# A change to a kernel

A Trainium2 kernel in raw Bass. Each change is traced through the code before it is run; then its result is given, and at the end why.

## The inputs

From the reference program:

~~~python
kernel_name = 'mk_flamingo_gated_d2_seqx_r8_b286d2'
~~~

The reference program's inputs, by name, type and shape:

~~~text
x: float32 [4, 256, 128]
ctx_512: float32 [4, 512, 64]
g_xattn: float32 [2]
g_ffn: float32 [2]
L0_xattn_Wk: float32 [128, 128]
L0_xattn_bk: float32 [128]
L0_xattn_Wq: float32 [128, 128]
L0_xattn_bq: float32 [128]
L0_xattn_Wv: float32 [128, 128]
L0_xattn_bv: float32 [128]
L0_xattn_Wck: float32 [64, 128]
L0_xattn_bck: float32 [128]
L0_xattn_Wcq: float32 [128, 128]
L0_xattn_bcq: float32 [128]
L0_xattn_Wcv: float32 [64, 128]
L0_xattn_bcv: float32 [128]
L0_xattn_Wp: float32 [128, 128]
L0_xattn_bp: float32 [128]
L0_ffn_gate_w: float32 [8, 128]
L0_ffn_wi_gate: float32 [8, 512, 128]
L0_ffn_wi_up: float32 [8, 512, 128]
L0_ffn_wo: float32 [8, 128, 512]
L1_xattn_Wq: float32 [128, 128]
L1_xattn_bq: float32 [128]
L1_xattn_Wk: float32 [64, 128]
L1_xattn_bk: float32 [128]
L1_xattn_Wv: float32 [64, 128]
L1_xattn_bv: float32 [128]
L1_ffn_Wg: float32 [8, 128]
L1_ffn_bg: float32 [8]
L1_ffn_w1: float32 [8, 256, 128]
L1_ffn_w2: float32 [8, 128, 128]
~~~

## The kernel

This version passes the check below. Parts that the changes do not touch are left out, as marked.

~~~python
from contextlib import ExitStack
import concourse.bass as bass
from concourse import mybir
F32 = mybir.dt.float32
BF16 = mybir.dt.bfloat16
U32 = mybir.dt.uint32
ALU = mybir.AluOpType
ACT = mybir.ActivationFunctionType
AX = mybir.AxisListType
P = 128
BANK = 512
EPS = 1e-5
CAPACITY_FACTOR = 1.25
NEG = -1.0e30
Q_PART = (0, 0, 0, 1, 1, 2)
K_PART = (0, 1, 2, 0, 1, 0)
B_Q, B_CQ, B_K = range(3)
def flamingo_gated_kernel(nc, a, out):
    B, S, D = a["x"].shape
    SC, DC = a["ctx_512"].shape[1:]
    H = 16
    HD = D // H
    SCALE = float(HD) ** -0.5
    NT = B * S // P
    QT = S // P
    NC = B * SC // P
    CT = SC // P
    TOK = B * S
    E = a["L0_ffn_gate_w"].shape[0]
    NF0 = a["L0_ffn_wi_gate"].shape[1] // P
    NF1 = a["L1_ffn_w1"].shape[1] // 2 // P
    CAPACITY = max(int(TOK / E * CAPACITY_FACTOR), 1)
    assert D == P and QT == 2 and CT == 4 and NF1 == 1 and NF0 == 4 and E == 8 and HD == 8
    PAIR, PAR = H // 2, 2
    NPROD = len(Q_PART)
    GROUP = 64 // HD
    M_ROW = NPROD
    QW = 2 * S
    KW = S + SC
    XW = QW + KW
    HA = HD + 1
    QUAD = 4
    ZW = 4 * (D + 1)
    NPT = 2 * 3 * QUAD
    P_BATCHES = 3
    S2_BANK, S2_RING = 4, 3
    ctx = ExitStack()
    with ctx:
        def sb(name, shape, dt=F32):
            return ctx.enter_context(nc.sbuf_tensor(name, shape, dt))
        def sem(name):
            return ctx.enter_context(nc.semaphore(name))
# ... lines 53 to 75 left out
        gw_t = sb("gw_t", [P, 2, E])
        ident = sb("ident", [P, P])
        ident_b = sb("ident_b", [P, P], BF16)
        mask_b = sb("mask_b", [P, P], BF16)
# ... lines 80 to 99 left out
        N_P_PARTS = P_BATCHES * 3 * XW // (2 * BANK)
        N_P_MORE = NPT - 2 * (2 * XW // BANK) - N_P_PARTS
# ... lines 102 to 129 left out
        def q_place(first, n):
            return qcat[:, :].rearrange("p a b n -> p (a b n)").bitcast(F32)[:, first:first + n]
        def k_place(slot, first, n):
            return kcat[:, slot].rearrange("p b n -> p (b n)").bitcast(F32)[:, first:first + n]
        EW = 3 * NF0 * P
        N_SPARE = 2
        assert KW * PAIR // 2 == 2 * EW
        SLOTS = 2 * CAPACITY
        NST = 3
        ST_ROWS = (P, P, SLOTS - 2 * P)
        assert 0 < ST_ROWS[2] <= P and SLOTS % 64 == 0
        ZROWS = E * SLOTS
        rows_in = nc.dram_tensor("rows_in", [ZROWS, D + 1], F32, kind="Internal").ap()
        rows_back = nc.dram_tensor("rows_back", [2 * TOK, D], F32, kind="Internal").ap()
# ... lines 144 to 156 left out
        def raw_f(e):
            return k_place(e // 2, e % 2 * EW, EW) if e < E - N_SPARE else raw1_f[:, (e - E + N_SPARE) * EW:(e - E + N_SPARE + 1) * EW]
        def w_t_f(e):
            return k_place(3, e * EW, EW) if e < 2 else raw_f(e - 2)
        raw = [raw_f(e).rearrange("p (m n d) -> p m n d", m=3, n=NF0) for e in range(E)]
        w_t = [w_t_f(e).rearrange("p (m f) -> p m f", m=3) for e in range(E)]
        hh = q_place(0, 2 * NF0 * SLOTS).rearrange("p (s f k) -> p s f k", s=2, f=NF0)
        hh1 = q_place(0, 2 * BANK).rearrange("p (s k) -> p s k", s=2)
        xs_t = p_more[:, 0:2 * SLOTS].rearrange("p (s k) -> p s k", s=2)
        AFTER_HH = 2 * NF0 * SLOTS
# ... lines 167 to 180 left out
        psum = ctx.enter_context(nc.psum_tensor("psum", [P, 8 * BANK], F32))
        def bank(i, n=1):
            return psum[:, i * BANK:(i + n) * BANK]
# ... lines 184 to 244 left out
        count_full = sem("count_full")
        raw_in = [sem(f"raw_in{e}") for e in range(E)]
        raw1_in = sem("raw1_in")
        tr_full = [sem(f"tr_full{i}") for i in range(2)]
        wt_in = [sem(f"wt_in{i}") for i in range(2)]
        gu_full = [sem(f"gu_full{i}") for i in range(2)]
        sg_in = [sem(f"sg_in{i}") for i in range(2)]
# ... lines 252 to 254 left out
        kv1_full = sem("kv1_full")
        kv1_act = sem("kv1_act")
        q1_full = sem("q1_full")
        q1_act = sem("q1_act")
# ... lines 259 to 268 left out
        def linker(eng, s):
            count = [0]
            def link(ins):
                count[0] += 1
                ins.then_inc(s, 1)
                eng.wait_ge(s, count[0])
            return link
# ... lines 276 to 279 left out
        N_FIRST = len(jobs) - 5
        for b in range(B):
            jobs += [("v", b), ("cv", b)]
        JOB_RING = (4, 5, 6)
        job_bank = [j % 8 if j < N_FIRST else JOB_RING[(j - N_FIRST) % len(JOB_RING)] for j in range(len(jobs))]
        N_TO_MIX = len(jobs) - N_FIRST
        def job_at(kind, index):
            return jobs.index((kind, index))
        def taken_count(j):
            return j + 1
        def wait_taken(eng, j):
            eng.wait_ge(job_act, taken_count(j))
        NPART = 2 * B
        PP = PAIR // 2
        def units_of(part):
            first = PP * (part % 2)
            u = [("cross", part, t, pair) for t in range(QT) for pair in range(first, first + PP)]
            u += [("late", part, 1, g) for g in range(first // 2, (first + PP) // 2)]
            return u + [("early", part, 0, first // 4)]
        TURN_LAG = 2
# ... lines 300 to 310 left out
        LEAD = N1 + 7
        def pass1_before(step):
            return min(len(pass1), LEAD + -(-step * (N1 + 1) // (3 * PP)))
        NHEAD = B * H
        def q_cols(kind):
            return kind * S
        def k_cols(kind):
            return kind * S
        NHT = TOK // BANK
        TPH = BANK // P
        EARLY = 3 * QT
        EARLY_AT = dict(rows=84, project=86, turn=92, router=94, count=98)
        def groups_of(i):
            return {0: ((0, 2), (2, 4), (4, 8)), 1: ((0, EARLY), (EARLY, 8))}.get(i, ((0, 4), (4, 8)))
        def expert_weights(e):
            return [a["L0_ffn_wi_gate"][e].rearrange("(n f) d -> f n d", f=P),
                    a["L0_ffn_wi_up"][e].rearrange("(n f) d -> f n d", f=P),
                    a["L0_ffn_wo"][e].rearrange("d (n f) -> d n f", f=P)]
        block = ctx.enter_context(nc.Block())
        O_BANK = 7
        TAKE_AT = 0
        N_ZERO = 2
        FAR = 1.0e6
        N_CONSTS = 13
        DOWN_AFTER = 1
        KV1_BANK = [2, 3, 4, 5] * 2
        N_IN_LATE = 11
        N_IN_WCK, N_IN_WQ, N_IN_W = 2, 6, 6
        UNITS1 = [(s, e) for s in range(NHT) for e in range(E)]
        CHOOSE_AFTER, WEIGH_AFTER = 2, 3
        HALF_AFTER = 1
        DN_BANK = [6, 7, 1, 0]
        def taken_after(i):
            return 0 if i < WEIGH_AFTER else min(i, 2 * (i - WEIGH_AFTER) + 1)
        LG_BANK = [2, 0]
        COUNT_BANK = [3, 7]
        def every(cat, b, r):
            return cat[r:P:GROUP, b]
        def lay_out_q(b):
            for r in range(NPROD):
                yield every(qcat, b, r), parts[:, b, Q_PART[r], 0:QW]
        def lay_out_k(b, first, end):
            for r in range(NPROD):
                yield every(kcat, b, r)[:, :, first:end], parts[:, b, K_PART[r], QW + first:QW + end]
        SPLIT_DVE = 2
        def wait_laid(eng, b):
            eng.wait_ge(cat_in[b], 16 * 2 * NPROD)
            if b == 0:
                eng.wait_ge(self_in, 16 * NPROD)
        NG = NHEAD // QUAD
        STEPS = 3 * QUAD // 2
        TURN_AT = 1
        ROUNDS_AT = ((), (0, 1), (2,), (3,), (4,), (5,))
# ... lines 364 to 371 left out
        def s2_bank(place):
            return bank(S2_BANK + place % S2_RING)
        def unit_of(head, part):
            return 6 * (head // 2) + 2 * part + head % 2
        @block.sync
        def _(sp):
# ... lines 378 to 384 left out
            def pad(b):
                for r in (M_ROW, M_ROW + 1):
                    sp.dma_start(every(kcat, b, r), ones_b[:, :]).then_inc(pad_in[b], 16)
                    sp.dma_start(every(qcat, b, r), zeros[:, 0:QW // 2].bitcast(BF16)).then_inc(pad_in[b], 16)
            def lay_out_batch(b):
                sp.wait_ge(parts_in, b + 1)
                for q, k in zip(lay_out_q(b), lay_out_k(b, 0, KW)):
                    for dst, src in (q, k):
                        sp.dma_start(dst, src).then_inc(cat_in[b], 16)
# ... lines 394 to 405 left out
            def load(dst, src):
                sp.dma_start(dst, src).then_inc(in_late, 16)
                count[0] += 1
            def load_late():
                load(w_p[:, :], a["L0_xattn_Wp"])
                load(b_p[:, :], a["L0_xattn_bp"].partition_broadcast(P))
                load(gw_rows[:, 0, :], a["L0_ffn_gate_w"])
                load(gw_rows[:, 1, :], a["L1_ffn_Wg"])
                load(b_g[:, :], a["L1_ffn_bg"].partition_broadcast(P))
                load(w1_q[:, :], a["L1_xattn_Wq"])
                load(b1_row[:, :], a["L1_xattn_bq"].unsqueeze(0))
                for w, n in ((w1_k, "k"), (w1_v, "v")):
                    load(w[0:DC, :], a["L1_xattn_W" + n])
                    load(w[DC:DC + 1, :], a["L1_xattn_b" + n].unsqueeze(0))
                assert count[0] == N_IN_LATE, count[0]
            def load_experts(b):
                if b < 3:
                    sp.wait_ge(s2_full, 3 * H * (b + 1))
                for e in (2 * b, 2 * b + 1):
                    for m, w in enumerate(expert_weights(e)):
                        sp.dma_start(raw[e][:, m, :, :], w).then_inc(raw_in[e], 16)
            pad(1)
            lay_out_batch(1)
# ... lines 429 to 463 left out
            raw1_of = [w1[0], w1[1], a["L1_ffn_w2"].rearrange("e d f -> d e f")]
            sp.wait_ge(tr_full[0], 3 * E)
            for m in range(3):
                sp.dma_start(raw1[:, :, m, :], raw1_of[m]).then_inc(raw1_in, 16)
# ... lines 468 to 480 left out
        def _(pool):
            link = linker(pool, pool_step)
            made = [0]
            def const(ins):
                made[0] += 1
                ins.then_inc(consts, 1)
                pool.wait_ge(consts, made[0])
            link(pool.memset(ident[:, :], 0.0))
            const(pool.affine_select(out=ident[:, :], in_=ident[:, :], pattern=[[-1, P]], compare_op=ALU.not_equal,
                                     fill=1.0, base=0, channel_multiplier=1))
            const(pool.memset(half_neg[:, :], -0.5))
            const(pool.memset(c_t[DC:DC + 1, 0:SC], 1.0))
            pool.memset(ones_b[:, :], 1.0).then_inc(zero_in, 1)
            def rstd_group(i, first, end):
                tiles = slice(first, end)
                pool.wait_ge(stats_in[i], end)
                link(pool.tensor_scalar(ln_rstd[:, tiles], ln_mv[:, tiles, 1], EPS, None, ALU.add))
                pool.tensor_tensor(ln_rstd[:, tiles], ln_rstd[:, tiles], half_neg[:, tiles],
                                   ALU.pow).then_inc(rstd_in[i], 1)
            def rstd(i):
                for first, end in groups_of(i):
                    rstd_group(i, first, end)
# ... lines 503 to 505 left out
            for first, end in groups_of(0)[1:]:
                rstd_group(0, first, end)
            const(pool.tensor_copy(ident_b[:, :], ident[:, :]))
            link(pool.memset(mask_b[:, :], 0.0))
            const(pool.affine_select(out=mask_b[:, :], in_=mask_b[:, :], pattern=[[-1, P]], compare_op=ALU.is_ge,
# ... lines 511 to 536 left out
            def normalise(n):
                pool.wait_ge(rec_in, n + 1)
                link(pool.tensor_tensor(o_n[:, n % 2].rearrange("p k h d -> p (k h) d"),
                                        o_sb[:, n % 2].rearrange("p k h d -> p (k h) d")[:, :, 0:HD],
                                        o_rec[:, n % 2].rearrange("p k h -> p (k h)").unsqueeze(2)
                                        .to_broadcast([P, 2 * QT * QUAD, HD]), ALU.mult))
                b, at = n // (H // QUAD), n % (H // QUAD) * QUAD * HD
                pool.tensor_tensor(y_sb[:, QT * b:QT * (b + 1), at:at + QUAD * HD],
                                   o_n[:, n % 2, 0:QT].rearrange("p t h d -> p t (h d)"),
                                   o_n[:, n % 2, QT:2 * QT].rearrange("p t h d -> p t (h d)"),
                                   ALU.add).then_inc(y_in, 1)
            def add_bias():
                pool.wait_ge(in_late, 16 * N_IN_LATE)
                pool.wait_ge(tanh_in, 1)
                link(pool.tensor_scalar(bp_g[:, :], b_p[:, :], tanh_g[:, 0:1], None, ALU.mult))
                pool.tensor_tensor(x1_sb[:, :, :], x_sb[:, :, :], bp_g[:, :].unsqueeze(1).to_broadcast([P, NT, D]),
                                   ALU.add).then_inc(xb_in, 1)
# ... lines 554 to 571 left out
            def put(t, k):
                pool.indirect_dma_start(out=rows_in[0:E * SLOTS, :],
                                        out_offset=bass.IndirectOffsetOnAxis(ap=put_at[:, k, t:t + 1], axis=0),
                                        in_=h_rows[:, t, :], in_offset=None, bounds_check=E * SLOTS - 1,
                                        oob_is_err=False).then_inc(put_out, 16)
            normalise(NG - 2)
            pool.wait_ge(zeroed, 16 * N_ZERO)
            pool.wait_ge(put_in, 1)
            for i in range(2 * EARLY):
                if i == 3:
                    normalise(NG - 1)
# ... lines 583 to 585 left out
            pool.wait_ge(put_in, 2)
            for t in range(EARLY, NT):
                for k in range(2):
                    put(t, k)
# ... lines 590 to 601 left out
        def _(act):
            link = linker(act, act_step)
            count = [0]
            def load(dst, src):
                act.dma_start(dst, src).then_inc(in_w, 16)
                count[0] += 1
# ... lines 608 to 613 left out
            def split_middle(b):
                act.wait_ge(rest_in, b + 1)
                act.activation(parts[:, b, 1, :], qk_r[:, b % 2, :], ACT.Copy).then_inc(mid_in, 1)
            for j, (kind, i) in enumerate(jobs):
                if j == job_at("k", 0) + 1:
# ... lines 619 to 633 left out
                if kind == "ct":
                    act.activation(c_t[0:DC, i * BANK:(i + 1) * BANK], src[0:DC, :], ACT.Copy).then_inc(job_act, 1)
                elif kind == "xt":
                    act.activation(h_t[:, i * S:(i + 1) * S], src[:, 0:S], ACT.Copy).then_inc(job_act, 1)
                elif kind == "bias":
                    act.activation(b_col[:, :], src[:, 0:3], ACT.Copy).then_inc(job_act, 1)
                elif kind == "q":
                    act.wait_ge(job_act, taken_count(job_at("bias", 0)))
# ... lines 642 to 647 left out
                elif kind == "v":
                    act.activation(v_aug[:, QT * i:QT * (i + 1), :, 0:HD],
                                   src[:, 0:QT * D].rearrange("p (t h d) -> p t h d", t=QT, h=H),
                                   ACT.Copy).then_inc(job_act, 1)
                elif kind == "cv":
                    act.activation(v_aug[:, NT + CT * i:NT + CT * (i + 1), :, 0:HD],
                                   src.rearrange("p (t h d) -> p t h d", t=CT, h=H), ACT.Copy).then_inc(job_act, 1)
                else:
                    act.activation(dst[:, QW + S:XW], src[:, :], ACT.Copy).then_inc(job_act, 1)
                    if i >= SPLIT_DVE:
                        act.wait_ge(job_act, taken_count(j))
                        act.activation(parts[:, i, 0, :], dst, ACT.Copy).then_inc(high_act, 1)
            act.wait_ge(in_w, 16 * N_IN_W)
            act.activation(tanh_g[:, :], gates[:, :], ACT.Tanh).then_inc(tanh_in, 1)
            def take_values(n):
                act.wait_ge(pv_done, n + 1)
                if n >= 1:
                    act.wait_ge(o_full, n)
                act.activation(ot_sb[:, :], bank(O_BANK), ACT.Copy).then_inc(ot_in, 1)
            act.wait_ge(parts_in, B)
            parts_under = {}
# ... lines 669 to 672 left out
            def take_sums(n):
                act.wait_ge(o_full, n + 1)
                if n >= 2:
                    act.wait_ge(y_in, n - 1)
                act.activation(o_sb[:, n % 2], s2_bank(ot_place[n]).rearrange("p (k h c) -> p k h c", k=2 * QT, h=QUAD)
                               [:, :, :, 0:HA], ACT.Copy).then_inc(p_in, 1)
            for u in range(3 * NHEAD):
                head, w = 2 * (u // 6) + u % 2, (S + P if u % 6 < 2 else BANK)
# ... lines 681 to 687 left out
                n, k = u // (3 * QUAD), u % (3 * QUAD)
                if k == TAKE_AT and n >= 2:
                    take_values(n - 2)
                if k == 2 * TURN_AT + 1 and n >= 2:
                    take_sums(n - 2)
            take_values(NG - 2)
            take_sums(NG - 2)
            take_values(NG - 1)
            take_sums(NG - 1)
            def take_ht(i):
                act.wait_ge(ht_full[i], 1)
                act.activation(h_t[:, 0:BANK], bank(0), ACT.Copy).then_inc(ht_act[i], 1)
            def weigh(layer):
                act.wait_ge(gap_in[layer], 2 - layer)
                act.activation(e_gap[:, :], gap[:, :], ACT.Exp).then_inc(e_gap_in[layer], 1)
            def take_weights(e, j):
                k = 3 * e + j
                act.wait_ge(tr_full[0], k + 1)
                if j == 0 and e >= 2:
                    act.wait_ge(tr_full[0], 3 * (e - 1))
                act.activation(w_t[e][:, j, :], bank(k % 2), ACT.Copy).then_inc(wt_in[0], 1)
            def routed_experts():
                def take_down(e):
                    act.wait_ge(dn_full[0], e + 1)
                    if e >= 2:
                        act.wait_ge(eo_out[e % 2], 48 * (e // 2))
                    act.activation(eo[:, e % 2, 0:2], bank(6)[:, 0:2 * D].rearrange("p (t d) -> p t d", t=2), ACT.Copy)
                    act.activation(eo[0:ST_ROWS[2], e % 2, 2], bank(6)[0:ST_ROWS[2], 2 * D:3 * D],
                                   ACT.Copy).then_inc(dn_taken[0], 1)
                for e in range(E):
                    for f in range(NF0):
                        i = NF0 * e + f
                        act.wait_ge(gu_full[0], i + 1)
                        if i >= 2:
                            act.wait_ge(hh_in[0], i - 1)
                        act.activation(sg[:, i % 2, 0:SLOTS], bank(2 + 2 * (i % 2))[:, 0:SLOTS],
                                       ACT.Silu).then_inc(sg_in[0], 1)
                        if f == DOWN_AFTER + 1 and e > 0:
                            take_down(e - 1)
                take_down(E - 1)
            def dense_experts():
                take_ht(3)
                act.activation(table[:, :], half_neg[:, 0:1], ACT.Silu)
                for i in range(len(UNITS1)):
                    act.wait_ge(gu_full[1], i + 1)
                    if i >= 2:
                        act.wait_ge(hh_in[1], i - 1)
                    act.activation(sg[:, i % 2, :], bank(2 + 2 * (i % 2)), ACT.Silu).then_inc(sg_in[1], 1)
                    if i == WEIGH_AFTER:
                        weigh(1)
            for j in range(3):
                take_weights(0, j)
            for j in range(2 * B):
                act.wait_ge(kv1_full, j + 1)
                src = bank(KV1_BANK[j])
                if j < B:
                    act.activation(k1_t[:, j * BANK:(j + 1) * BANK], src, ACT.Copy).then_inc(kv1_act, 1)
                else:
                    dst = v1[:, CT * (j - B):CT * (j - B + 1), :]
                    act.activation(dst, src.rearrange("p (t d) -> p t d", t=CT), ACT.Copy).then_inc(kv1_act, 1)
            for e in range(1, E):
                for j in range(3):
                    take_weights(e, j)
            weigh(0)
            routed_experts()
            act.activation(table[:, :], half_neg[:, 0:1], ACT.Exp)
            for e in range(E):
                act.wait_ge(tr_full[1], e + 1)
                act.activation(w1_t[:, e], bank(e % 2)[:, 0:3 * P].rearrange("p (m f) -> p m f", m=3),
                               ACT.Copy).then_inc(wt_in[1], 1)
            take_ht(2)
            for s in range(NHT):
                act.wait_ge(q1_full, s + 1)
                act.activation(q1_t[:, s, :], bank(4 + s), ACT.Identity,
                               bias=b1_col[:, :]).then_inc(q1_act, 1)
            for t in range(NT):
                act.wait_ge(nm1_in, t + 1)
                if t >= 2:
                    act.wait_ge(p1t_full, t - 1)
                act.activation(p1[:, t % 2, :], bank(t % 2), ACT.Exp, bias=s1_nmax[:, t:t + 1],
                               accum_out=s1_sum[:, t:t + 1]).then_inc(p1_in, 1)
            dense_experts()
        @block.vector
        def _(dve):
            link = linker(dve, dve_step)
            def permute(dst, src):
                dve.tensor_copy(dst.rearrange("k (par d pair) -> k par d pair", pair=PAIR, par=PAR),
                                src[:, :].rearrange("k (pair par d) -> k par d pair", pair=PAIR, par=PAR))\
                   .then_inc(perm_in, 1)
            def halves(s):
                return range(s * TPH, (s + 1) * TPH)
            def statistics(i, s, x):
                tiles = range(*groups_of(i)[s])
                for t in tiles:
                    ins = dve.bn_stats(ln_stats[:, t, :], x[:, t, :])
                link(ins)
                for t in tiles:
                    dve.bn_aggr(ln_mv[:, t, :], ln_stats[:, t, :]).then_inc(stats_in[i], 1)
            def normalise(i, s, x):
                dve.wait_ge(rstd_in[i], s + 1)
                for t in range(*groups_of(i)[s]):
                    dve.tensor_scalar(h_sb[:, t, :], x[:, t, :], ln_mv[:, t, 0:1], ln_rstd[:, t:t + 1],
                                      ALU.subtract, ALU.mult).then_inc(h_in[i], 1)
# ... lines 791 to 801 left out
            def split(b, first, end, last):
                cols = slice(first, end)
                link(dve.tensor_copy(parts[:, b, 0, cols], qk[:, b, cols]))
                ins = dve.tensor_tensor(qk_r[:, b, cols], qk[:, b, cols], parts[:, b, 0, cols], ALU.subtract)
                if last:
                    ins.then_inc(rest_in, 1)
                    dve.wait_ge(rest_in, b + 1)
                else:
                    link(ins)
                link(dve.tensor_copy(parts[:, b, 1, cols], qk_r[:, b, cols]))
                ins = dve.tensor_tensor(parts[:, b, 2, cols], qk_r[:, b, cols], parts[:, b, 1, cols], ALU.subtract)
                ins.then_inc(parts_in if last else early_in, 1)
# ... lines 814 to 825 left out
            def split_max(n):
                dve.wait_ge(s1_free, split_after[n] + 1)
                whole = nmax[:, n % 2].rearrange("p t r q k -> p (t r) (q k)")
                part = [nmax_p[:, n % 2, :, i, :] for i in range(3)]
                link(dve.tensor_copy(part[0], whole))
                link(dve.tensor_tensor(nmax_r[:, :, :], whole, part[0], ALU.subtract))
                link(dve.tensor_copy(part[1], nmax_r[:, :, :]))
                dve.tensor_tensor(part[2], nmax_r[:, :, :], part[1], ALU.subtract).then_inc(split_in, 1)
            def divide(n):
                dve.wait_ge(p_in, ot_place[n] + 1)
                dve.reciprocal(o_rec[:, n % 2].rearrange("p k h -> p (k h)"),
                               o_sb[:, n % 2].rearrange("p k h d -> p (k h) d")[:, :, HD]).then_inc(rec_in, 1)
# ... lines 838 to 867 left out
            def take_rows_turned(dst, full, taken, pieces):
                for n, (number, place, first, end) in enumerate(pieces):
                    dve.wait_ge(full, number)
                    dve.tensor_copy(dst[:, first * P:end * P], bank(place)[:, 0:(end - first) * P]).then_inc(taken, 1)
            def add_projected(number, place, first, end):
                rows = x1_sb[:, first:end, :].rearrange("p t d -> p (t d)")
                dve.wait_ge(proj_full, number)
                dve.scalar_tensor_tensor(out=rows, in0=bank(place)[:, 0:(end - first) * P], scalar=tanh_g[:, 0:1], in1=rows,
                                         op0=ALU.mult, op1=ALU.add).then_inc(x1_in, 1)
            def take_ht(i):
                dve.wait_ge(ht_full[i], 2)
                dve.tensor_copy(h_t[:, BANK:TOK], bank(1)).then_inc(ht_dve[i], 1)
            def choose(layer, group=0, first=0, end=NT):
# ... lines 881 to 898 left out
                if layer == 0:
                    dve.tensor_copy(pick_b[:, :, tiles, :], pick[:, :, tiles, :]).then_inc(pick_in, 1)
            def weigh(layer):
                dve.wait_ge(e_gap_in[layer], 1)
                link(dve.tensor_scalar(w_top[:, 1, :], e_gap[:, :], 1.0, None, ALU.add))
                link(dve.reciprocal(w_top[:, 0, :], w_top[:, 1, :]))
                link(dve.tensor_tensor(w_top[:, 1, :], w_top[:, 0, :], e_gap[:, :], ALU.mult))
            def combine():
                link(dve.tensor_tensor(pick[:, :, :, :].rearrange("p k t e -> p (k t) e"),
                                       pick[:, :, :, :].rearrange("p k t e -> p (k t) e"),
                                       w_top[:, :, :].rearrange("p k t -> p (k t)").unsqueeze(2)
                                       .to_broadcast([P, 2 * NT, E]), ALU.mult))
                link(dve.tensor_tensor(comb[:, :, :], pick[:, 0, :, :], pick[:, 1, :, :], ALU.add))
            def flat(x):
                return x[:, :, :].rearrange("p k t -> p (k t)")
            def route(group, first, end):
                n = end - first
                def of(x):
                    return x[:, :, first:end]
# ... lines 918 to 930 left out
            def weigh_routed():
                weigh(0)
                link(dve.tensor_tensor(flat(w_top), flat(w_top), flat(valid), ALU.mult))
                link(dve.tensor_scalar(flat(w_top), flat(w_top), tanh_g[:, 2:3], None, ALU.mult))
            def ways_back():
                for e in range(E):
                    dve.wait_ge(xs_in[e], 16 * 2)
                for rows, tiles in ((slice(0, P), slice(0, 2)), (slice(0, ST_ROWS[2]), slice(2, NST))):
                    number = xs[rows, :, tiles, D]
                    f, n = back_f[rows, :, tiles], tiles.stop - tiles.start
                    link(dve.tensor_scalar(f, number, 0.0, FAR, ALU.is_equal, ALU.mult))
                    link(dve.tensor_tensor(f, f, number, ALU.add))
                    link(dve.tensor_tensor(f, f, rank_off[rows, tiles].unsqueeze(1)
                                           .to_broadcast([rows.stop, E, n]), ALU.add))
                    dve.tensor_copy(back_at[rows, :, tiles], f).then_inc(back_in, 1)
            def routed_experts():
                def take_rows(e):
                    dve.wait_ge(xt_full, e + 1)
                    dve.tensor_copy(xs_t[:, e % 2, :], bank(7)[:, 0:SLOTS]).then_inc(xt_in, 1)
                take_rows(0)
                for e in range(E):
                    for f in range(NF0):
                        i = NF0 * e + f
                        dve.wait_ge(sg_in[0], i + 1)
                        if f == 0 and e >= 2:
                            dve.wait_ge(dn_full[0], e - 1)
                        dve.tensor_tensor(hh[:, e % 2, f, 0:SLOTS], bank(3 + 2 * (i % 2))[:, 0:SLOTS],
                                          sg[:, i % 2, 0:SLOTS], ALU.mult).then_inc(hh_in[0], 1)
                        if f == 2 and e + 1 < E:
                            take_rows(e + 1)
                    if e == 0:
                        ways_back()
                for s in range(NHT):
                    dve.wait_ge(got_in[s], 16 * 2)
                    for t in halves(s):
                        ins = dve.scalar_tensor_tensor(out=x_sb[:, t, :], in0=got[:, 0, t, :],
                                                       scalar=w_top[:, 0, t:t + 1], in1=x1_sb[:, t, :],
                                                       op0=ALU.mult, op1=ALU.add)
                    link(ins)
                    for t in halves(s):
                        ins = dve.scalar_tensor_tensor(out=x_sb[:, t, :], in0=got[:, 1, t, :],
                                                       scalar=w_top[:, 1, t:t + 1], in1=x_sb[:, t, :],
                                                       op0=ALU.mult, op1=ALU.add)
                    link(ins)
                    statistics(2, s, x_sb)
            def dense_experts():
                def take_down(n):
                    s, e = UNITS1[n]
                    dve.wait_ge(dn_full[1], n + 1)
                    if e > 0:
                        dve.wait_ge(dn_taken[1], n)
                    for t in range(TPH):
                        src, dst = bank(DN_BANK[n % 4])[:, t * P:(t + 1) * P], acc[:, s * TPH + t, :]
                        weight = comb[:, s * TPH + t, e:e + 1]
                        if e == 0:
                            ins = dve.tensor_scalar(dst, src, weight, None, ALU.mult)
                        else:
                            ins = dve.scalar_tensor_tensor(out=dst, in0=src, scalar=weight, in1=dst,
                                                           op0=ALU.mult, op1=ALU.add)
                    ins.then_inc(dn_taken[1], 1)
                    if e == E - 1:
                        dve.wait_ge(dn_taken[1], n + 1)
                        half = slice(s * TPH, (s + 1) * TPH)
                        whole = "p t d -> p (t d)"
                        dve.scalar_tensor_tensor(out=x_sb[:, half, :].rearrange(whole),
                                                 in0=acc[:, half, :].rearrange(whole), scalar=tanh_g[:, 3:4],
                                                 in1=x1_sb[:, half, :].rearrange(whole),
                                                 op0=ALU.mult, op1=ALU.add).then_inc(x4_in, 1)
                for i in range(len(UNITS1)):
# ... lines 1000 to 1010 left out
                    if i == WEIGH_AFTER:
                        weigh(1)
                        combine()
                    for n in range(taken_after(i - 1), taken_after(i)):
                        take_down(n)
                take_down(len(UNITS1) - 1)
            divide(NG - 5)
            take_rows_turned(y_t, yt_full, yt_in, ((1, 0, 0, 4), (2, 1, 4, EARLY)))
            divide(NG - 4)
            dve.wait_ge(xb_in, 1)
            add_projected(1, 2, 0, 4)
            add_projected(2, 3, 4, EARLY)
            dve.wait_ge(gw_full, 1)
            dve.tensor_copy(gw_t[:, :, :], bank(3)[:, 2 * P:2 * P + 2 * E].rearrange("p (l e) -> p l e", l=2))
# ... lines 1025 to 1028 left out
            divide(NG - 3)
            take_rows_turned(h_t, ht_full[1], ht_dve[1], ((1, 0, 0, 4), (2, 1, 4, EARLY)))
            choose(0, 0, 0, EARLY)
            divide(NG - 2)
            route(0, 0, EARLY)
            divide(NG - 1)
            take_rows_turned(y_t, yt_full, yt_in, ((3, 0, EARLY, NT),))
            add_projected(3, 1, EARLY, NT)
            dve.wait_ge(x1_in, 3)
            statistics(1, 1, x1_sb)
            normalise(1, 1, x1_sb)
            take_rows_turned(h_t, ht_full[1], ht_dve[1], ((3, 0, EARLY, NT),))
            choose(0, 1, EARLY, NT)
            route(1, EARLY, NT)
            weigh_routed()
            routed_experts()
            for s in range(NHT):
                normalise(2, s, x_sb)
            take_ht(2)
            def max1(t):
                dve.wait_ge(sc1_full, t + 1)
                dve.tensor_reduce(s1_nmax[:, t:t + 1], bank(t % 2), AX.X, ALU.max, negate=True).then_inc(nm1_in, 1)
            def add_values(t):
                dve.wait_ge(o1_full, t + 1)
                dve.scalar_tensor_tensor(out=x1_sb[:, t, :], in0=bank(4 + t % 2)[:, 0:D], scalar=s1_rec[:, t:t + 1],
                                         in1=x_sb[:, t, :], op0=ALU.mult, op1=ALU.add).then_inc(x3_in, 1)
                if t % TPH == TPH - 1:
                    dve.wait_ge(x3_in, t + 1)
                    statistics(3, t // TPH, x1_sb)
# ... lines 1058 to 1074 left out
        def _(pe):
            pe.wait_ge(consts, 1)
            def project(j):
# ... lines 1078 to 1082 left out
                if kind == "xt":
                    for t in range(QT * i, QT * i + QT):
                        pe.wait_ge(h_in[0], t + 1)
                        ins = pe.transpose(dst[:, (t % QT) * P:(t % QT + 1) * P], h_sb[:, t, :], ident[:, :])
                elif kind == "ct":
                    pe.wait_ge(in_ctx[min(i, 1)], 16)
                    for t in range(4 * i, 4 * i + 4):
                        ins = pe.transpose(dst[0:DC, (t % 4) * P:(t % 4 + 1) * P], c_sb[:, t, :], ident[:, :])
                elif kind == "bias":
                    pe.wait_ge(perm_in, 5)
                    ins = pe.transpose(dst[:, 0:3], b_perm[:, :], ident[0:3, 0:3])
                elif kind == "q":
                    wait_taken(pe, job_at("xt", i))
# ... lines 1096 to 1211 left out
            def turn_values(n):
                pe.wait_ge(ot_in, n + 1)
                if ot_place[n] >= S2_RING:
                    pe.wait_ge(p_in, ot_place[n] - S2_RING + 1)
                dst = s2_bank(ot_place[n])
                for k in range(2 * QT):
                    ins = pe.transpose(dst[:, k * P:(k + 1) * P], ot_sb[:, k * P:(k + 1) * P], ident[:, :])
                ins.then_inc(o_full, 1)
            ROUNDS = 2 + CT
# ... lines 1221 to 1232 left out
            def turn_rows(src, ready, full, place, first, end):
                for t in range(first, end):
                    ready(t)
                    ins = pe.transpose(bank(place)[:, (t - first) * P:(t - first + 1) * P], src[:, t, :], ident[:, :])
                ins.then_inc(full, 1)
            def y_ready(t):
                pe.wait_ge(y_in, H // QUAD * (t // QT + 1))
            def h_ready(t):
                pe.wait_ge(h_in[1], t + 1)
            def project_rows(number, place, first, end):
                pe.wait_ge(yt_in, number)
                for t in range(first, end):
                    ins = pe.matmul(bank(place)[:, (t - first) * P:(t - first + 1) * P], y_t[:, t * P:(t + 1) * P], w_p[:, :],
                                    start=True, stop=True)
                ins.then_inc(proj_full, 1)
            def route_rows(taken, first, end):
                pe.wait_ge(ht_dve[1], taken)
                for t in range(first, end):
                    ins = pe.matmul(bank(LG_BANK[0])[:, t * E:(t + 1) * E], h_t[:, t * P:(t + 1) * P], gw_t[:, 0, :],
                                    start=True, stop=True)
                ins.then_inc(lg_full[0], 1)
            def count_rows(group, first, end):
                pe.wait_ge(pick_in, group + 1)
                n = end - first
                dst = bank(COUNT_BANK[group])[:, 0:2 * n * E].rearrange("p (k t e) -> p k t e", k=2, t=n)
                pe.matmul(dst, upto_b[:, :], pick_b[:, :, first:end, :], start=True, stop=False, skip_group_check=True)
                for d in range(1, end):
                    skip = max(d - first, 0)
                    ins = pe.matmul(dst[:, :, skip:n, :], ones_b[:, 0:P], pick_b[:, :, first + skip - d:end - d, :],
                                    start=False, stop=(d == end - 1), skip_group_check=True)
                ins.then_inc(count_full, 1)
            def route_early(step):
                if step == EARLY_AT["rows"]:
                    pe.wait_ge(s1_free, len(pass1))
                    turn_rows(y_sb, y_ready, yt_full, 0, 0, 4)
                    turn_rows(y_sb, y_ready, yt_full, 1, 4, EARLY)
                elif step == EARLY_AT["project"]:
                    pe.wait_ge(in_late, 16 * N_IN_LATE)
                    for layer in range(2):
                        pe.transpose(bank(3)[:, 2 * P + layer * E:2 * P + (layer + 1) * E], gw_rows[:, layer, :], ident[0:E, 0:E])
                    pe.transpose(bank(3)[:, 2 * P + 2 * E:2 * P + 2 * E + 1], b1_row[:, :], ident[0:1, 0:1]).then_inc(gw_full, 1)
                    project_rows(1, 2, 0, 4)
                    project_rows(2, 3, 4, EARLY)
                elif step == EARLY_AT["turn"]:
                    turn_rows(h_sb, h_ready, ht_full[1], 0, 0, 4)
                    turn_rows(h_sb, h_ready, ht_full[1], 1, 4, EARLY)
                elif step == EARLY_AT["router"]:
                    pe.wait_ge(gw_in, 1)
                    route_rows(2, 0, EARLY)
                elif step == EARLY_AT["count"]:
                    count_rows(0, 0, EARLY)
            for step in range(STEPS * (NG + 1)):
                n, k = step // STEPS, step % STEPS
                while done < pass1_before(step):
                    pass1_unit(done)
                    done += 1
                if n < NG:
                    scores2(step)
                if n >= 2 and k == TURN_AT:
                    turn_values(n - 2)
                if n >= 1:
                    for r in ROUNDS_AT[k]:
                        values(n - 1, r)
                route_early(step)
            turn_values(NG - 1)
            pe.wait_ge(p_in, ot_place[NG - 1] + 1)
            turn_rows(y_sb, y_ready, yt_full, 0, EARLY, NT)
            project_rows(3, 1, EARLY, NT)
            def transpose_half(i, s):
                for t in range(TPH):
                    pe.wait_ge(h_in[i], s * TPH + t + 1)
                    ins = pe.transpose(bank(s)[:, t * P:(t + 1) * P], h_sb[:, s * TPH + t, :], ident[:, :])
                ins.then_inc(ht_full[i], 1)
            def transpose_h(i):
                for s in range(NHT):
                    transpose_half(i, s)
            def router():
                for t in range(NT):
                    pe.wait_ge((ht_act if t < TPH else ht_dve)[3], 1)
                    ins = pe.matmul(bank(LG_BANK[1])[:, t * E:(t + 1) * E], h_t[:, t * P:(t + 1) * P], gw_t[:, 1, :],
                                    start=True, stop=True)
                ins.then_inc(lg_full[1], 1)
            def transpose_weights(e, j):
                k = 3 * e + j
                if j == 0:
                    pe.wait_ge(raw_in[e], 48)
                if k >= 2:
                    pe.wait_ge(wt_in[0], k - 1)
                for f in range(NF0):
                    ins = pe.transpose(bank(k % 2)[:, f * P:(f + 1) * P], raw[e][:, j, f, :], ident[:, :])
                ins.then_inc(tr_full[0], 1)
            def routed_experts():
                def transpose_rows(e):
                    pe.wait_ge(xs_in[e], 16 * 2)
                    if e > 0:
                        pe.wait_ge(xt_in, e)
                    for t in range(NST):
                        m = ST_ROWS[t]
                        ins = pe.transpose(bank(7)[:, t * P:t * P + m], xs[0:m, e, t, 0:D], ident[0:m, 0:m])
                    ins.then_inc(xt_full, 1)
                def go_down(e):
                    pe.wait_ge(wt_in[0], 3 * (e + 1))
                    pe.wait_ge(hh_in[0], NF0 * (e + 1))
                    if e > 0:
                        pe.wait_ge(dn_taken[0], e)
                    for t in range(NST):
                        m = ST_ROWS[t]
                        for f in range(NF0):
                            ins = pe.matmul(bank(6)[0:m, t * D:(t + 1) * D], hh[:, e % 2, f, t * P:t * P + m],
                                            w_t[e][:, 2, f * P:(f + 1) * P], start=(f == 0), stop=(f == NF0 - 1))
                    ins.then_inc(dn_full[0], 1)
                transpose_rows(0)
                for e in range(E):
                    for f in range(NF0):
                        i = NF0 * e + f
                        if f == 0:
                            pe.wait_ge(wt_in[0], 3 * e + 2)
                            pe.wait_ge(xt_in, e + 1)
                        if i >= 2:
                            pe.wait_ge(hh_in[0], i - 1)
                        for m in range(2):
                            ins = pe.matmul(bank(2 + 2 * (i % 2) + m)[:, 0:SLOTS], w_t[e][:, m, f * P:(f + 1) * P],
                                            xs_t[:, e % 2, :], start=True, stop=True)
                        ins.then_inc(gu_full[0], 1)
                        if f == DOWN_AFTER and e > 0:
                            go_down(e - 1)
                        if f == 2 and e + 1 < E:
                            transpose_rows(e + 1)
                go_down(E - 1)
            def dense_experts():
                transpose_half(3, 0)
                def go_down(n):
                    s, e = UNITS1[n]
                    pe.wait_ge(hh_in[1], n + 1)
                    if n >= 4:
                        pe.wait_ge(dn_taken[1], n - 3)
                    for t in range(TPH):
                        ins = pe.matmul(bank(DN_BANK[n % 4])[:, t * P:(t + 1) * P], hh1[:, n % 2, t * P:(t + 1) * P],
                                        w1_t[:, e, 2, :], start=True, stop=True)
                    ins.then_inc(dn_full[1], 1)
                for i, (s, e) in enumerate(UNITS1):
                    if e == 0:
                        pe.wait_ge([ht_act, ht_dve][s][3], 1)
                    if i == 1:
                        pe.wait_ge(x3_in, NT)
                    if i >= 2:
                        pe.wait_ge(hh_in[1], i - 1)
                    for m in range(2):
                        ins = pe.matmul(bank(2 + 2 * (i % 2) + m), w1_t[:, e, m, :],
                                        h_t[:, s * BANK:(s + 1) * BANK], start=True, stop=True)
                    ins.then_inc(gu_full[1], 1)
                    if i == HALF_AFTER:
                        transpose_half(3, 1)
                        router()
                    elif i == HALF_AFTER + 1:
                        for n in range(i):
                            go_down(n)
                    elif i > HALF_AFTER + 1:
                        go_down(i - 1)
                go_down(len(UNITS1) - 1)
            turn_rows(h_sb, h_ready, ht_full[1], 0, EARLY, NT)
            route_rows(3, EARLY, NT)
            for j in range(3):
                transpose_weights(0, j)
            def context(j):
                if j >= 4:
                    pe.wait_ge(kv1_act, j - 3)
                dst = bank(KV1_BANK[j])
                if j < B:
                    ins = pe.matmul(dst, w1_k[:, :], c_t[:, j * SC:(j + 1) * SC], start=True, stop=True)
                else:
                    for c in range(CT):
                        tok = (CT * (j - B) + c) * P
                        ins = pe.matmul(dst[:, c * P:(c + 1) * P], c_t[:, tok:tok + P], w1_v[:, :],
                                        start=True, stop=True)
                ins.then_inc(kv1_full, 1)
            count_rows(1, EARLY, NT)
            for j in range(2 * B):
                context(j)
            for e in range(1, E):
                for j in range(3):
                    transpose_weights(e, j)
            pe.wait_ge(kv1_act, 2 * B)
            routed_experts()
            pe.wait_ge(raw1_in, 16 * 3)
            pe.wait_ge(wt_in[0], 3 * E)
            for e in range(E):
                if e >= 2:
                    pe.wait_ge(wt_in[1], e - 1)
                for m in range(3):
                    ins = pe.transpose(bank(e % 2)[:, m * P:(m + 1) * P], raw1[:, e, m, :], ident[:, :])
                ins.then_inc(tr_full[1], 1)
            pe.wait_ge(wt_in[1], E)
            transpose_h(2)
            pe.wait_ge(kv1_act, 2 * B)
            for s in range(NHT):
                pe.wait_ge([ht_act, ht_dve][s][2], 1)
                pe.matmul(bank(4 + s), w1_q[:, :], h_t[:, s * BANK:(s + 1) * BANK],
                          start=True, stop=True).then_inc(q1_full, 1)
            def scores1(t):
                pe.wait_ge(q1_act, t // TPH + 1)
                if t >= 2:
                    pe.wait_ge(p1_in, t - 1)
                b = t // QT
                pe.matmul(bank(t % 2), q1_t[:, t // TPH, t % TPH * P:(t % TPH + 1) * P], k1_t[:, b * SC:(b + 1) * SC],
                          start=True, stop=True).then_inc(sc1_full, 1)
            def values1(t):
                pe.wait_ge(p1t_in, t + 1)
                if t < NHT:
                    pe.wait_ge(q1_act, t + 1)
                if t >= 2:
                    pe.wait_ge(x3_in, t - 1)
                for c in range(CT):
                    ins = pe.matmul(bank(4 + t % 2)[:, 0:D], p1_t[:, t % 2, c * P:(c + 1) * P], v1[:, CT * (t // QT) + c, :],
                                    start=(c == 0), stop=(c == CT - 1))
                ins.then_inc(o1_full, 1)
            scores1(0)
            for t in range(NT):
# ... lines 1451 to 1455 left out
                for c in range(CT):
                    ins = pe.transpose(bank(2 + t % 2)[:, c * P:(c + 1) * P], p1[:, t % 2, c * P:(c + 1) * P], ident[:, :])
                ins.then_inc(p1t_full, 1)
                if t >= 1:
# ... lines 1460 to 1462 left out
_INS = ['x', 'ctx_512', 'g_xattn', 'g_ffn', 'L0_xattn_Wk', 'L0_xattn_bk', 'L0_xattn_Wq', 'L0_xattn_bq', 'L0_xattn_Wv',
# ... lines 1464 to 1467 left out
def kernel(**inputs):
# ... lines 1469 to 1474 left out
    for name in _INS:
        arr = _np.ascontiguousarray(inputs[name])
        arrays[f"in_{name}_dram"] = arr
        aps[name] = nc.dram_tensor(f"in_{name}_dram", arr.shape, _mybir.dt.from_np(arr.dtype),
                                   kind="ExternalInput").ap()
    out = nc.dram_tensor("out_0_dram", inputs["x"].shape, _mybir.dt.float32, kind="ExternalOutput").ap()
# ... lines 1481 to 1484 left out
~~~

## The check

Each version is built for the chip and then run in the instruction-level simulator with its race detector on. The run must end, and the outputs must be finite and agree with the reference within bounds. A version can fail by a data race, a semaphore race, a deadlock, NaN or inf, wrong values, a read of memory that it has not written, or a refusal by the build. The simulator fills memory that was never written with NaN and refuses most reads of bytes that still belong to an earlier tile.

## Change 1, to the kernel above

~~~diff
--- before.py
+++ after.py
@@ -340,6 +340,8 @@
         CHOOSE_AFTER, WEIGH_AFTER = 2, 3
         HALF_AFTER = 1
         DN_BANK = [6, 7, 1, 0]
+        W_BANK = [4, 5]
+        WEIGH_AT = 12
         def taken_after(i):
             return 0 if i < WEIGH_AFTER else min(i, 2 * (i - WEIGH_AFTER) + 1)
         LG_BANK = [2, 0]
@@ -705,7 +707,7 @@
                 act.wait_ge(tr_full[0], k + 1)
                 if j == 0 and e >= 2:
                     act.wait_ge(tr_full[0], 3 * (e - 1))
-                act.activation(w_t[e][:, j, :], bank(k % 2), ACT.Copy).then_inc(wt_in[0], 1)
+                act.activation(w_t[e][:, j, :], bank(W_BANK[k % 2]), ACT.Copy).then_inc(wt_in[0], 1)
             def routed_experts():
                 def take_down(e):
                     act.wait_ge(dn_full[0], e + 1)
@@ -735,8 +737,11 @@
                     act.activation(sg[:, i % 2, :], bank(2 + 2 * (i % 2)), ACT.Silu).then_inc(sg_in[1], 1)
                     if i == WEIGH_AFTER:
                         weigh(1)
-            for j in range(3):
-                take_weights(0, j)
+            for n in range(3 * E):
+                if n == WEIGH_AT:
+                    weigh(0)
+                take_weights(n // 3, n % 3)
+            routed_experts()
             for j in range(2 * B):
                 act.wait_ge(kv1_full, j + 1)
                 src = bank(KV1_BANK[j])
@@ -745,11 +750,6 @@
                 else:
                     dst = v1[:, CT * (j - B):CT * (j - B + 1), :]
                     act.activation(dst, src.rearrange("p (t d) -> p t d", t=CT), ACT.Copy).then_inc(kv1_act, 1)
-            for e in range(1, E):
-                for j in range(3):
-                    take_weights(e, j)
-            weigh(0)
-            routed_experts()
             act.activation(table[:, :], half_neg[:, 0:1], ACT.Exp)
             for e in range(E):
                 act.wait_ge(tr_full[1], e + 1)
@@ -1296,8 +1296,24 @@
                 route_early(step)
             turn_values(NG - 1)
             pe.wait_ge(p_in, ot_place[NG - 1] + 1)
+            def transpose_weights(e, j):
+                k = 3 * e + j
+                if j == 0:
+                    pe.wait_ge(raw_in[e], 48)
+                if k >= 2:
+                    pe.wait_ge(wt_in[0], k - 1)
+                for f in range(NF0):
+                    ins = pe.transpose(bank(W_BANK[k % 2])[:, f * P:(f + 1) * P], raw[e][:, j, f, :], ident[:, :])
+                ins.then_inc(tr_full[0], 1)
+            turned = [0]
+            def turn_weights(n):
+                for i in range(n):
+                    transpose_weights(turned[0] // 3, turned[0] % 3)
+                    turned[0] += 1
             turn_rows(y_sb, y_ready, yt_full, 0, EARLY, NT)
+            turn_weights(1)
             project_rows(3, 1, EARLY, NT)
+            turn_weights(5)
             def transpose_half(i, s):
                 for t in range(TPH):
                     pe.wait_ge(h_in[i], s * TPH + t + 1)
@@ -1312,15 +1328,6 @@
                     ins = pe.matmul(bank(LG_BANK[1])[:, t * E:(t + 1) * E], h_t[:, t * P:(t + 1) * P], gw_t[:, 1, :],
                                     start=True, stop=True)
                 ins.then_inc(lg_full[1], 1)
-            def transpose_weights(e, j):
-                k = 3 * e + j
-                if j == 0:
-                    pe.wait_ge(raw_in[e], 48)
-                if k >= 2:
-                    pe.wait_ge(wt_in[0], k - 1)
-                for f in range(NF0):
-                    ins = pe.transpose(bank(k % 2)[:, f * P:(f + 1) * P], raw[e][:, j, f, :], ident[:, :])
-                ins.then_inc(tr_full[0], 1)
             def routed_experts():
                 def transpose_rows(e):
                     pe.wait_ge(xs_in[e], 16 * 2)
@@ -1391,9 +1398,12 @@
                         go_down(i - 1)
                 go_down(len(UNITS1) - 1)
             turn_rows(h_sb, h_ready, ht_full[1], 0, EARLY, NT)
+            turn_weights(1)
             route_rows(3, EARLY, NT)
-            for j in range(3):
-                transpose_weights(0, j)
+            turn_weights(3)
+            count_rows(1, EARLY, NT)
+            turn_weights(3 * E - turned[0])
+            routed_experts()
             def context(j):
                 if j >= 4:
                     pe.wait_ge(kv1_act, j - 3)
@@ -1406,14 +1416,8 @@
                         ins = pe.matmul(dst[:, c * P:(c + 1) * P], c_t[:, tok:tok + P], w1_v[:, :],
                                         start=True, stop=True)
                 ins.then_inc(kv1_full, 1)
-            count_rows(1, EARLY, NT)
             for j in range(2 * B):
                 context(j)
-            for e in range(1, E):
-                for j in range(3):
-                    transpose_weights(e, j)
-            pe.wait_ge(kv1_act, 2 * B)
-            routed_experts()
             pe.wait_ge(raw1_in, 16 * 3)
             pe.wait_ge(wt_in[0], 3 * E)
             for e in range(E):
~~~

### Trace

1. The hunks in order.
- Constants: `W_BANK = [4, 5]`, `WEIGH_AT = 12`.
- ScalarE `take_weights` reads `bank(W_BANK[k % 2])` instead of `bank(k % 2)`; semaphores `tr_full[0]`, `wt_in[0]` unchanged.
- ScalarE order: 24 `take_weights`, `weigh(0)` before number 12, `routed_experts()`, then the eight `kv1_full`/`kv1_act` copies into `k1_t`, `v1`.
- ScalarE: the old takes, `weigh(0)` and `routed_experts()` leave their place after the kv1 copies.
- TensorE: `transpose_weights` writes banks 4/5; transposes k=0 after `turn_rows(y_sb...)`, k=1..5 after `project_rows(3, ...)`.
- TensorE: old definition removed.
- TensorE: k=6 after `turn_rows(h_sb...)`, k=7..9 after `route_rows(3, ...)`, `count_rows(1, ...)`, k=10..23, `routed_experts()`.
- TensorE: `context(j)` (banks 2, 3, 4, 5) now follows `routed_experts()`; one `pe.wait_ge(kv1_act, 2 * B)` is removed.

2. Numbers. NF0=4 and E=8; `KW * PAIR // 2 == 2 * EW` gives KW=768, S=256, SC=512. SLOTS must be a multiple of 64 in (256, 384], so 320, CAPACITY=160, TOK=1024, B=4, NT=8, NG=16. `turned` runs 1, 6, 7, 10, 24, so all 24 transposes are issued once.

3. Are banks 4 and 5 free for k=0 and k=1? They belong to the S2 ring (`S2_BANK, S2_RING = 4, 3`). TensorE first passes `pe.wait_ge(p_in, ot_place[NG - 1] + 1)`. `take_sums(NG - 1)` is the last ring reader on ScalarE and supplies that count. The increments inside the ScalarE unit loop are left out. On the printed lines this wait closes it.

4. The weight ring itself. k=0,1 need only `raw_in[0] >= 48`; k=2 waits `wt_in[0] >= 1`, k=23 waits `wt_in[0] >= 22`, the take of k=21 on the same bank 5. ScalarE waits `tr_full[0] >= k + 1`. Both directions are ordered. `w_t[e]` for e>=2 overwrites `raw_f(e - 2)` after `tr_full[0] >= 3 * (e - 1)`, which the first wait already implies. `w_t[0]`, `w_t[1]` sit in `kcat` slot 3, read by `scores2` (body left out); those matmuls precede transpose k=0 on TensorE, and the Trainium skill, PSUM — Partial Sum Buffer, states that matmuls start and complete in program order.

5. Deadlock through `weigh(0)`? It waits `gap_in[0] >= 2`, which comes from the second `choose(0, 1, EARLY, NT)` (lines left out), needing `route_rows(3, ...)`. Before `route_rows`, TensorE's highest wait is k=6: `wt_in[0] >= 5`, met by takes 0..4, all ahead of `weigh(0)`. Takes 0..11 need `tr_full[0] >= 12`; k=10, 11 follow `count_rows(1, ...)`, which waits `pick_in >= 2` from VectorE `choose`, with no ScalarE step in the printed lines. k=14 waits `wt_in[0] >= 13`, which arrives after `weigh(0)`. VectorE `weigh_routed` waits `e_gap_in[0] >= 1`, given at n=12. No cycle forms.

6. Banks 4/5 at the entry of `routed_experts()`. Gate/up trip i writes `bank(2 + 2 * (i % 2) + m)`.
- i=0: banks 2, 3, after `wt_in[0] >= 2` and `xt_in >= 1`.
- i=1: banks 4, 5. f=1 and i<2, so no wait stands between i=0 and i=1.
The last readers of banks 4 and 5 are now ScalarE takes k=22 (bank 4) and k=23 (bank 5). The highest `wt_in[0]` TensorE has seen is 22, covering takes up to k=21. Before the change the weights used banks 0/1, and the removed `pe.wait_ge(kv1_act, 2 * B)` cleared banks 2 to 5.
Does another chain close it? `transpose_rows(0)` waits `xs_in[0]`, which follows the puts and `route`. `xt_in >= 1` comes from VectorE `take_rows(0)`, after `weigh_routed`, which only implies ScalarE reached n=12. `hh_in[0]` is first waited at i=2. `wt_in[0] >= 3 * e + 2` reaches 23 only at e=7. The loader of `xs` is left out; no printed line ties it to `wt_in[0]`.
So the matmuls of i=1 write `bank(4)[:, 0:320]` and `bank(5)[:, 0:320]` with nothing ordering them after `act.activation(w_t[7][:, 1, :], bank(4), ...)` and `act.activation(w_t[7][:, 2, :], bank(5), ...)`. The same skill page states that two engines on one bank and quadrant at once collide. This is an unordered read and write on the same bytes; the latency before `xs_in[0]` may hide it in time but gives no order.

7. Banks 2/3/7 at i=0. Bank 2 held router logits read by `choose`, bank 7 the counts read by `route(1, ...)`, bank 3 the early counts. `xt_in >= 1` follows all of these in VectorE's stream, and `xs_in[0]` follows `put_in >= 2`. These close as far as printed.

8. `context(j)` after `routed_experts()`. `go_down(7)` waits `hh_in[0] >= 32`: the multiply of i=31 read bank 5 after `sg_in[0] >= 32`, so ScalarE reads of banks 2/4 and VectorE reads of 3/5 are done. j=0..3 write banks 2 to 5 safely; j=4 waits `kv1_act >= 1`, j=7 waits `>= 4`. ScalarE reaches the copies after `take_down(7)`, which needs `dn_full[0] >= 8`, already issued. The wait on `hh_in[0]` settles it.

9. Storage of `k1_t`, `v1`, `c_t`, `raw1`. Their definitions are left out. `AFTER_HH` and `raw1_f` show aliasing: `raw_f(6)`, `raw_f(7)` live in `raw1_f`, reloaded after `sp.wait_ge(tr_full[0], 3 * E)`, unchanged. `w_t[7]` is `raw_f(5)`, outside it. Whether the later write of `k1_t`/`v1` or the later read of `c_t` meets an alias cannot be read from the printed lines.

10. Layer-1 tail. The `raw1` transposes use banks 0/1, whose last users are `turn_rows(h_sb...)` and `project_rows(3, 1, ...)`, covered by `ht_dve[1] >= 3` and `h_in[1]`. The query matmuls on banks 4/5 keep `pe.wait_ge(kv1_act, 2 * B)`. The `w1_t` takes follow the kv1 copies on ScalarE, which wait only on TensorE work issued earlier. No new operand form appears, so the build has nothing new to refuse.

11. Weighing. No deadlock is found in steps 5, 8 and 10. The first fault met is step 6: trip i=1 of the TensorE `routed_experts()` overwrites banks 4 and 5 while the ScalarE takes k=22 and k=23 are not ordered before it, the highest wait being `wt_in[0] >= 22`. The missing order holds on every schedule, unless a left-out wait ahead of the `xs` loads supplies it. Wrong `w_t[7]` values would be a consequence only. The alias question of step 9 comes later and is merely possible. The forecast is a data race on PSUM banks 4/5.

Verdict before the run: it fails with a data race (chance of passing: 14 in 100).

### Result

The version failed with a data race.

~~~text
PsumBankConflict: PSUM bank conflict (core 0): PE WRITE(psum) and the earlier Activation READ(psum) both use PSUM bank 4, partitions 0-31, and nothing orders them: the earlier instruction is Activation instruction #298 and engine PE is only synchronized with Activation instructions through #297.
Prior Instruction I-1305 : ACT Activation wait:S[tr_full0]>=23 out=[dt.float32@kcat_set+8192:[[12288, 128], [1, 512]]] in=[dt.float32@psum_set+2048:[[4096, 128], [1, 512]], 0, 1, 0] func=ActivationFunctionType.Copy  update:S[wt_in0]++1
Current Instruction I-4368 :  PE Matmult out=[dt.float32@psum_set+2048:[[4096, 128], [1, 320]]] in=[dt.float32@p_more_set:[[1536, 128], [1, 320]], dt.float32@kcat_set+9344:[[12288, 128], [1, 128]]] start_tensor_calc=True stop_tensor_calc=True tile_size=(128, 128) tile_position=(0, 0) 
~~~

## Trying a fix

Step 6 found this fault. In the message, Activation #298, waiting tr_full0 >= 23, is the take of k=22 from bank 4; the Matmult writing 320 columns there is trip i=1. One wait for `wt_in[0]` at 24 covers it and k=23 on bank 5.

~~~diff
--- before.py
+++ after.py
@@ -1404,4 +1404,5 @@
             count_rows(1, EARLY, NT)
             turn_weights(3 * E - turned[0])
+            pe.wait_ge(wt_in[0], 3 * E)
             routed_experts()
             def context(j):
~~~

The wait orders all 24 weight takes before any gate or up matmul, so banks 4 and 5 are both free at i=1. It cannot close a cycle on the printed lines: all 24 transposes are issued before it, and `weigh(0)` needs only `choose`, which needs `route_rows(3, ...)`, also issued. The remaining risk is the later `context` work: `c_t`, `k1_t` or `v1` may share storage with something used meanwhile, in left-out lines. Chance of passing: 76 in 100.

The patched version passed the check.

The run confirms that a wait for count 24 clears banks 4 and 5; the patched version was not run on a chip. The patch cures the fault with more order than needed: `transpose_rows(0)` and trip i=0, on banks 7, 2 and 3, now also wait for all 24 takes. A wait at i=1 alone would be enough by the printed lines. The storage risk in the forecast rested on left-out lines.

## Why change 1 failed

The Trainium skill, PSUM — Partial Sum Buffer, asks for an order between two engines that use one PSUM bank and quadrant. Before the change the takes read banks 0 and 1, and `pe.wait_ge(kv1_act, 2 * B)` cleared banks 2 to 5 ahead of the gate and up matmuls.

On a chip the same page gives a collision error and wrong read data when the accesses overlap; whether timing lets them overlap there is not run.

The trace in hindsight. Step 6 decided it: "The highest `wt_in[0]` TensorE has seen is 22" holds. The result settles the doubt of steps 6 and 11: the left-out lines ahead of the `xs` loads do not order the take of k=22 before the matmul of trip i=1. Step 2 reaches 320 rightly, though its range alone also admits 384: with S=256 and E=8, `SLOTS` is 80 times B, and only B=4 fits. Steps 3, 4, 5 and 7 rested partly on left-out lines, and step 9 left the aliasing of `k1_t`, `v1` and `c_t` open. The patched version leaves the storage as the change had it, and the simulator found no fault there; on a chip that is not run.

To carry over. When a two-bank producer and consumer ring is moved onto PSUM banks that the next phase writes, compare the producer's last wait inside the ring with the consumer's final count: a wait of `k - 1` leaves the last two reads uncovered, so the next writer of those banks needs a wait of its own, unless another chain of waits already orders it after those reads.
